# A change to a kernel

A Trainium2 kernel in raw Bass. Each change is traced through the code before it is run; then its result is given, and at the end why.

## The inputs

The reference program's inputs, by name, type and shape:

~~~text
L0_attn_x: float32 [4, 1024, 256]
L0_attn_Wq: float32 [256, 256]
L0_attn_bq: float32 [256]
L0_attn_Wk: float32 [256, 256]
L0_attn_bk: float32 [256]
L0_attn_Wv: float32 [256, 256]
L0_attn_bv: float32 [256]
L0_attn_Wo: float32 [256, 256]
L0_attn_bo: float32 [256]
L0_ffn_Wr: float32 [32, 256]
L0_ffn_U: float32 [32, 256, 16]
L0_ffn_V: float32 [32, 16, 256]
L0_ffn_attr: float32 [32, 32]
L0_ffn_Wa: float32 [1, 32]
L1_attn_Wq: float32 [256, 256]
L1_attn_Wk: float32 [256, 256]
L1_attn_Wv: float32 [256, 256]
L1_attn_Wo: float32 [256, 256]
L1_ffn_weight: float32 [256, 256]
L1_ffn_gamma: float32 [256]
L1_ffn_beta: float32 [256]
L1_ffn_ln_weight: float32 [256]
L1_ffn_ln_bias: float32 [256]
~~~

## The kernel

This version passes the check below. Parts that the changes do not touch are left out, as marked.

~~~python
import concourse.bass as bass
from concourse import mybir
from contextlib import ExitStack
import numpy as np
F32 = mybir.dt.float32
BF16 = mybir.dt.bfloat16
ALU = mybir.AluOpType
ACT = mybir.ActivationFunctionType
AX = mybir.AxisListType
P = 128
B, T, D = 4, 1024, 256
HEADS, DH = 16, 16
NT = T // P
KC = D // P
GH = 4
NG = HEADS // GH
SLOTS, RANK = 32, 16
FF = SLOTS * RANK
FC = FF // P
VA = DH + 1
HC = P // DH
EPS = 1e-5
Q_PARTS = (0, 0, 1, 0, 2, 1)
K_PARTS = (0, 1, 0, 2, 0, 1)
KR = len(Q_PARTS) * DH
KM = KR + 3
BIG = 3.0e38
SCALE = (1.0 / np.sqrt(DH), 1.0 / np.sqrt(T))
BANK = 512
NW = 2 * 2 * KC
W_BANKS, ST_BANKS, PT_SLOTS = 3, 3, 2
STAGES = [(s + b, l) for s in range(0, B, 2) for l in range(2) for b in range(2)]
NS = len(STAGES)
def max_units():
    out = []
    for qb in range(NT):
        for seg in range(1 if qb < 4 else 2):
            w = BANK if seg == 0 and qb >= 4 else (qb % 4 + 1) * P
            n = min(BANK // w, GH)
            out += [(seg, qb, j, n, w, seg == 1 or qb < 4) for j in range(0, GH, n)]
    return out
def exp_units():
    out = []
    for half in range(2):
        for kb in range(4 * half + 4):
            w = BANK - max(kb - 4 * half, 0) * P
            n = min(BANK // w, GH)
            out += [(half, kb, j, n, w) for j in range(0, GH, n)]
    return out
MAXU, EXPU = max_units(), exp_units()
NMX, NEX = len(MAXU), len(EXPU)
PVS = [(half, kb) for half in range(2) for kb in range(4 * half + 4)]
NPV = len(PVS)
PV_LAST = [max(u for u, e in enumerate(EXPU) if e[:2] == hk) for hk in PVS]
PV_FIRST = [min(u for u, e in enumerate(EXPU) if e[:2] == hk) for hk in PVS]
HALF_END = (3, NPV - 1)
def chunk(c):
    return c % 2, c // 4, c // 2 % 2
EMPTIES = {"wz": "act", "xT": "act", "gT": "act", "aT": "act"}
W_KINDS = ("wz", "fold", "xT", "qk", "router", "v", "hU", "gT", "ffn", "later", "max", "rows", "out", "aT", "wo")
def emptier(step):
    return EMPTIES.get(step[0], "dve")
def plan():
    jobs = {}
    def job(eng, step, cost, due, after, lag=60.0):
        jobs[eng, step] = (cost, due, after, lag)
    phase, lead = 170e3, 70e3
    tg = phase / NG
    mm = lambda cols, passes: cols * passes / 2.4 + 4 * passes
    dv = lambda cols: cols / 0.96 + 130
    ac = lambda cols: cols / 1.2 + 175
    PE_LAG = 230.0
    job("pe", ("wz",), 200, 0.0, [], PE_LAG)
    job("act", ("wz",), 300, 0.0, [("pe", ("wz",))])
    job("dve", ("init", 0), 5000, 25e3, [("act", ("wz",))])
    job("pool", ("wmax",), 1000, 0.0, [("dve", ("init", 0))])
    job("dve", ("init", 1), 1500, 27e3, [("pool", ("wmax",))])
    job("pe", ("fold",), 1000, 28e3, [("dve", ("init", 1))], PE_LAG)
    job("dve", ("fold",), 2500, 29e3, [("pe", ("fold",))])
    for k, (b, l) in enumerate(STAGES):
# ... lines 81 to 83 left out
        att = lambda f: t0 + f * phase
        at = lambda f: tp + f * pre
        old = k - 2
        if l == 0:
            job("sp", ("load", k), 2000, at(0), [("sp", ("store", old, h)) for h in range(2)] if old >= 0 else [], 6000.0)
        for i in range(4):
            src = [("sp", ("load", k))] if l == 0 else [("dve", ("wo", old, i))]
            job("dve", ("stats", k, i), 850, at(0.01 * i), src)
        job("dve", ("aggr", k), 1600 + 500 * l, at(0.04), [("dve", ("stats", k, i)) for i in range(4)]
            + ([("dve", ("norm", k - 1, 3))] if k else []))
        job("act", ("sqrt", k), 1600, at(0), [("dve", ("aggr", k))])
        job("dve", ("root", k), 1000, at(0.04), [("act", ("sqrt", k))]
            + ([("dve", ("ffn", k - 1, 3))] if k and STAGES[k - 1][1] else []))
        for i in range(4):
            prev = [("pe", ("xT", k, i - 2))] if i >= 2 else []
            gone = []
            if k:
                gone = [("pe", ("v", k - 1, 3)), ("pe", ("qk", k - 1, NW - 1)), ("pe", ("ffn", k - 1, 3))]
                gone += [("pe", ("hU", k - 1, NT - 1)), ("pe", ("router", k - 1))] if STAGES[k - 1][1] == 0 else []
            job("dve", ("norm", k, i), 820, at(0.05 + 0.01 * i), [("dve", ("root", k))] + prev)
            job("pe", ("xT", k, i), 460, at(0.05 + 0.01 * i), [("dve", ("norm", k, i))] + gone, PE_LAG)
            job("act", ("xT", k, i), ac(512), at(0.05 + 0.01 * i), [("pe", ("xT", k, i))])
        job("pool", ("bias", k), 4600, at(0.1), [("dve", ("norm", k, i)) for i in range(4)] + [("dve", ("fold",))])
        for c in range(NW):
            kind, ot, hf = chunk(c)
            due = at(0.1 + 0.03 * c) if ot == 0 else at(0.5 + 0.05 * (c - 4))
            land = [("sp", ("stack", k, 0))] if ot else ([("sp", ("stack", k - 1, 1))] if k else [])
            job("pe", ("qk", k, c), mm(1024, 4), due, [("act", ("xT", k, 2 * hf + 1))], PE_LAG)
            job("dve", ("qk", k, c), dv(512) * (4 if l == 0 else 1), due,
                [("pe", ("qk", k, c))] + ([("pool", ("third", k, c - 2))] if c > 1 else [("pool", ("third", k - 1, NW - 2 + c))] if k else []))
            job("act", ("first", k, c), 640, due, [("dve", ("qk", k, c))] + land)
            job("pool", ("rest", k, c), 1180, due, [("act", ("first", k, c))])
            job("act", ("second", k, c), 640, due, [("pool", ("rest", k, c))])
            job("pool", ("third", k, c), 1180, due, [("act", ("second", k, c))])
        for ot in range(KC):
            gone = [("pe", ("st", k - 1, 2 * ot + 1, NEX - 1))] if k else []
            job("sp", ("stack", k, ot), 27000, at(0.2) if ot == 0 else at(0.7),
                [("pool", ("third", k, 4 * ot + 3))] + gone, 3000.0)
        xt = [("act", ("xT", k, i)) for i in range(4)]
        if l == 0:
            job("pe", ("router", k), 1700, at(0.22), xt, PE_LAG)
            past = [j for j in range(k) if STAGES[j][1] == 1]
            job("dve", ("router", k), dv(256), at(0.22), [("pe", ("router", k))] + ([("pe", ("later", past[-1], 0))] if past else []))
            done = ("dve", ("router", k))
            held = [("dve", ("hU", j, NT - 1)) for j in range(k) if STAGES[j][1] == 0][-1:]
            for j, cost in enumerate((4000, 4200, 3600)):
                job("dve", ("moe", k, j), cost, at(0.24 + 0.03 * j), [done] + held)
                done = ("dve", ("moe", k, j))
            job("act", ("moe", k), 500, at(0.3), [done])
            job("dve", ("moe", k, 3), 5500, at(0.33), [("act", ("moe", k))])
            for n in range(NT):
                due = at(0.36 + 0.07 * n)
                job("pe", ("hU", k, n), mm(1024, 4), due, xt, PE_LAG)
                job("dve", ("hU", k, n), dv(512), due, [("pe", ("hU", k, n)), ("dve", ("moe", k, 3))]
                    + ([("pe", ("gT", k, n - 2))] if n > 1 else []))
                job("pe", ("gT", k, n), 460, due + 2e3, [("dve", ("hU", k, n))], PE_LAG)
                job("act", ("gT", k, n), ac(512), due + 2e3, [("pe", ("gT", k, n))]
                    + ([("pe", ("ffn", k, n - 2))] if n > 1 else []))
                job("pe", ("ffn", k, n), mm(1024, 4), due + 4e3, [("act", ("gT", k, n))], PE_LAG)
                job("dve", ("ffn", k, n), dv(256), due + 4e3, [("pe", ("ffn", k, n)), ("pool", ("bias", k))])
        else:
            for i in range(4):
                job("pe", ("ffn", k, i), mm(1024, 4), at(0.35 + 0.1 * i), xt + [("dve", ("fold",))], PE_LAG)
                job("dve", ("ffn", k, i), 2 * dv(256), at(0.35 + 0.1 * i), [("pe", ("ffn", k, i)), ("pool", ("bias", k))])
        gone = [("pe", ("pv", k - 1, NG - 1, NPV - 1))] if k else []
        for i in range(4):
            job("pe", ("v", k, i), mm(1024, 4), att(-0.02), xt + gone, PE_LAG)
            job("dve", ("v", k, i), 2 * dv(256), att(-0.02), [("pe", ("v", k, i))])
        if l == 1:
            for n in range(5, -1, -1):
                gated = [("dve", ("moe", j, 3)) for j in range(k) if STAGES[j][1] == 0]
                job("pool", ("suffix", k, n), 770, att(0.0), [("dve", ("v", k, i)) for i in range(4)] + gated
                    + ([("pool", ("suffix", k, n + 1))] if n < 5 else []))
            past = [j for j in range(k) if STAGES[j][1] == 1]
            for n in range(NT - 1, -1, -1):
                job("pe", ("later", k, n), mm(544 if n < 7 else 272, 4), att(0.03 + 0.01 * (7 - n)),
                    [("dve", ("v", k, i)) for i in range(4)] + ([("pool", ("suffix", k, n))] if n < 6 else []), PE_LAG)
                job("dve", ("later", k, n), dv(272), att(0.03 + 0.01 * (7 - n)), [("pe", ("later", k, n))]
                    + ([("pool", ("ev", past[-1], NG - 1))] if past else []))
        for g in range(NG):
            gs = t0 + g * tg
            for i, (seg, qb, j, n, wd, diag) in enumerate(MAXU):
                due = gs - tg + 0.8 * tg * i / NMX
                job("pe", ("max", k, g, i), mm(n * wd, 1) + 60 * n * diag, due, [("sp", ("stack", k, g // 2))], PE_LAG)
                before = ("rows", k, g - 1) if g else (("rows", k - 1, NG - 1) if k else None)
                job("dve", ("max", k, g, i), dv(n * wd), due, [("pe", ("max", k, g, i))]
                    + ([("dve", ("split",) + before[1:])] if before else []))
            last = [("dve", ("max", k, g, i)) for i in range(NMX)]
            job("dve", ("split", k, g), 1100 + 400 * l, gs - 0.2 * tg, last + ([("dve", before)] if before else [])
                + ([("pool", ("ev", past[-1], g))] if l and past else []))
            job("pe", ("rows", k, g), 60, -1.0, [("dve", ("split", k, g))], PE_LAG)
            sent = [("act", ("send",) + before[1:])] if before else []
            job("dve", ("rows", k, g), 230, -1.0, [("pe", ("rows", k, g))] + sent)
            gone = [("pe", ("st", k - 1, g, NEX - 1))] if k else []
            job("act", ("send", k, g), 100, -1.0, [("dve", ("rows", k, g))] + gone, 3500.0)
            if l == 1:
                job("act", ("e", k, g), 200, gs - 0.1 * tg, [("dve", ("split", k, g))])
                used = [("dve", ("out", k, g - 1, t)) for t in range(2)] if g else (
                    [("dve", ("out", past[-1], NG - 1, t)) for t in range(2)] if past else [])
# ... lines 183 to 185 left out
            for u, (half, kb, j, n, w) in enumerate(EXPU):
                due = gs + tg * u / NEX
                ordinal = (k * NG + g) * NEX + u
                free = []
                if ordinal >= ST_BANKS:
                    o = ordinal - ST_BANKS
                    free = [("act", ("exp", o // NEX // NG, o // NEX % NG, o % NEX))]
                job("pe", ("st", k, g, u), mm(n * w, 1) + 60 * n * (kb >= 4 * half), due, [("act", ("send", k, g))] + free, PE_LAG)
                v = PVS.index((half, kb))
                free = []
                if u == PV_FIRST[v]:
                    o = (k * NG + g) * NPV + v - PT_SLOTS
                    free = [("pe", ("pv", o // NPV // NG, o // NPV % NG, o % NPV))] if o >= 0 else []
                job("act", ("exp", k, g, u), ac(n * w), due, [("pe", ("st", k, g, u))] + free)
            for v, (half, kb) in enumerate(PVS):
                due = gs + tg * PV_LAST[v] / NEX - 500
                cols = BANK - max(kb - 4 * half, 0) * P
                free = []
                if kb == 0 and m + half >= 2:
                    o = m + half - 2
                    free = [("act", ("ocopy", o // 2 // NG, o // 2 % NG, o % 2))]
                job("pe", ("pv", k, g, v), mm(cols, 4) + 60, due, [("act", ("exp", k, g, PV_LAST[v]))] + free
                    + ([("dve", ("v", k, i)) for i in range(4)] if g == 0 and v == 0 else []), PE_LAG)
            for t in range(2):
                due = gs + tg * PV_LAST[HALF_END[t]] / NEX
                o = m + t - 2
                free = [("pe", ("out", o // 2 // NG, o // 2 % NG, o % 2))] if o >= 0 else []
                job("act", ("ocopy", k, g, t), ac(512), due - 600, [("pe", ("pv", k, g, HALF_END[t]))] + free)
                job("pe", ("out", k, g, t), 460, due, [("act", ("ocopy", k, g, t))], PE_LAG)
                gone = [("pe", ("aT", k - 1, 2 * t + i)) for i in range(2)] if k and g == 0 else []
                job("dve", ("out", k, g, t), 1250 + 1000 * l, due, [("pe", ("out", k, g, t))] + gone
                    + ([("pool", ("ev", k, g))] if l else []))
        for i in range(4):
            due = att(1.0) + 400 * i
            job("pe", ("aT", k, i), 460, due, [("dve", ("out", k, NG - 1, i // 2))], PE_LAG)
            o = (k, i - 2) if i > 1 else (k - 1, i + 2)
            job("act", ("aT", k, i), ac(512), due, [("pe", ("aT", k, i))] + ([("pe", ("wo",) + o)] if o[0] >= 0 else []))
            job("pe", ("wo", k, i), mm(1024, 4), due, [("act", ("aT", k, i))], PE_LAG)
            added = [("dve", ("ffn", k, n)) for n in range(NT if l == 0 else 4)]
            job("dve", ("wo", k, i), dv(512), due, [("pe", ("wo", k, i))] + added)
            if l == 1 and i % 2:
                job("sp", ("store", k, i // 2), 1200, due, [("dve", ("wo", k, i))], 4500.0)
    for eng, step in list(jobs):
        if eng == "pe" and step[0] in W_KINDS:
# ... lines 230 to 233 left out
def run_plan(jobs):
    engines = ("pe", "act", "dve", "pool", "sp")
    order = {e: [] for e in engines}
    clock = dict.fromkeys(engines, 0.0)
    left, ready, blocks = {}, {e: {} for e in engines}, {}
    for key, (cost, due, after, lag) in jobs.items():
# ... lines 240 to 248 left out
    def bank_free():
        if len(banks) < W_BANKS:
            return 0.0
        return emptied.get(banks[-W_BANKS])
# ... lines 253 to 271 left out
        start, e, step = best
        cost, due, after, lag = jobs[e, step]
# ... lines 274 to 277 left out
        if step[0] in W_KINDS:
# ... lines 279 to 290 left out
ORDER, PLANNED, ENDS = plan()
BANK_USES = [s for s in ORDER["pe"] if s[0] in W_KINDS]
PLACE = {s: i for i, s in enumerate(BANK_USES)}
TURN = {}
# ... lines 295 to 297 left out
    def __init__(self, sem, per=1, step=1):
        self.sem, self.per, self.step = sem, per, step
    def upto(self, k, n):
        return self.sem, (k * self.per + n) * self.step
def build(nc, a, out):
    ctx = ExitStack()
    with ctx:
        def sb(name, shape, dt=F32):
            return ctx.enter_context(nc.sbuf_tensor(name, shape, dt))
        def sem(name):
            return ctx.enter_context(nc.semaphore(name))
        QS = sb("QS", [P, HEADS * T], BF16)
        KS = sb("KS", [P, HEADS * T], BF16)
        parts = sb("parts", [P, 3, 2, T], BF16)
        PT = sb("PT", [P, PT_SLOTS, GH, BANK])
        x = sb("x", [P, 2, NT, D])
        xn = sb("xn", [P, 2, 2, D])
        xT = sb("xT", [P, KC, T])
        rope_b = sb("rope_b", [P, BANK])
        proj = sb("proj", [P, 2, BANK])
# ... lines 318 to 326 left out
        OT = sb("OT", [P, 2, BANK])
        attn = sb("attn", [P, NT, D])
        attnT = sb("attnT", [P, 2, KC, 2 * P])
        mxa = sb("mxa", [P, GH, NT])
        mxb = sb("mxb", [P, GH, 4])
# ... lines 332 to 353 left out
        ones = sb("ones", [P, P])
        w = {n: sb("w_" + n, [P, KC, D]) for n in ("q0", "k0", "v0", "o0", "q1", "k1", "v1", "o1", "f1")}
        w_r = sb("w_r", [P, KC, SLOTS])
        w_u = sb("w_u", [P, KC, FF])
        w_v = sb("w_v", [P, FC, D])
        cos = sb("cos", [P, T])
        sin = sb("sin", [P, T])
        bcol = sb("bcol", [P, 2, KC])
        lncol = sb("lncol", [P, 2, KC])
        brow = sb("brow", [P, 3, D])
        wmax = sb("wmax", [P, 2])
        lnb_wide = later_v[:, 0:2, :, :].rearrange("p h n v -> p (h n v)")[:, 0:KC * P].rearrange("p (c n) -> p c n", c=KC)
        const_row = later_v[:, 2:4, :, :].rearrange("p h n v -> p (h n v)")[:, 0:D]
        gamma_row = later_v[:, 8:10, :, :].rearrange("p h n v -> p (h n v)")[:, 0:D]
        attrT = later_v[0:SLOTS, 10, :, :].rearrange("p n v -> p (n v)")[:, 0:SLOTS]
        waB = later_v[0:SLOTS, 11, :, :].rearrange("p n v -> p (n v)")[:, 0:P]
        sign_low = later_v[:, 4:8, :, :].rearrange("p h n v -> p (h n v)")[:, 0:KC * D].rearrange("p (c n) -> p c n", c=KC)
        WB = ctx.enter_context(nc.psum_tensor("WB", [P, W_BANKS * BANK], F32))
        ST = ctx.enter_context(nc.psum_tensor("ST", [P, ST_BANKS * BANK], F32))
        O = ctx.enter_context(nc.psum_tensor("O", [P, 2 * BANK], F32))
        w_in = {n: sem("w_in_" + n) for n in ("first", "qk", "rest")}
        const_ok, pool_c, ones_ok = sem("const_ok"), sem("pool_c"), sem("ones_ok")
        awb_ok, wmx, wmx_all, folded = sem("awb_ok"), sem("wmx"), sem("wmx_all"), sem("folded")
        dve_chain, o_zero, wide_ok = sem("dve_chain"), sem("o_zero"), sem("wide_ok")
        bank_full = sem("bank_full")
        bank_empty = {"act": sem("bank_empty_act"), "dve": sem("bank_empty_dve")}
        x_in = [Signal(sem(f"x_in{s}"), step=16) for s in range(2)]
        y_out = [Signal(sem(f"y_out{s}"), 2, step=16) for s in range(2)]
        stats_ok = Signal(sem("stats_ok"), 4)
        veps_ok = Signal(sem("veps_ok"))
        root = Signal(sem("root"))
        normed = Signal(sem("normed"), NT)
        biased = Signal(sem("biased"))
        part1, rest1, part2, part3 = (Signal(sem(n), NW) for n in ("part1", "rest1", "part2", "part3"))
        stacked = [Signal(sem(f"stacked{o}"), 12, step=16) for o in range(KC)]
        moe_logits = Signal(sem("moe_logits"))
        moe_exp = Signal(sem("moe_exp"))
        suffix_ok = Signal(sem("suffix_ok"), 6)
        negmax_parts = Signal(sem("negmax_parts"), NG)
        negmax_in = Signal(sem("negmax_in"), NG, step=16)
        st_full = Signal(sem("st_full"), NG * NEX)
        exp_done = Signal(sem("exp_done"), NG * NEX)
        pv_done = Signal(sem("pv_done"), NG * NPV)
        o_copied = Signal(sem("o_copied"), NG * 2)
        clip_ready = Signal(sem("clip_ready"), NG)
        e_ready = Signal(sem("e_ready"), NG)
        ev_ready = Signal(sem("ev_ready"), NG)
        def bank_of(step):
            i = PLACE[step] % W_BANKS
            return WB[:, i * BANK:(i + 1) * BANK]
        def full(step):
            return bank_full, PLACE[step] + 1
        def empty(step):
            e = emptier(step)
            return bank_empty[e], TURN[e][step] + 1
        def second(k):
            return sum(l for _, l in STAGES[:k])
        def first(k):
            return k - second(k)
        def loads_before(k):
            return sum(1 for j in range(k % 2, k, 2) if STAGES[j][1] == 0)
        def stores_before(k):
            return sum(1 for j in range(k % 2, k, 2) if STAGES[j][1] == 1)
        block = ctx.enter_context(nc.Block())
        loads = {n: 0 for n in w_in}
        @block.sync
        def _(sp):
            def load(stage, dst, src):
                sp.dma_start(dst, src).then_inc(w_in[stage], 16)
                loads[stage] += 1
            def load_weight(stage, n):
                load(stage, w[n][:, :, :], a["w_" + n].rearrange("(c p) n -> p c n", p=P))
            def load_x(k):
                b = STAGES[k][0]
                if k >= 2:
                    sp.wait_ge(*y_out[k % 2].upto(stores_before(k), 0))
                sp.dma_start(x[:, k % 2, :, :], a["x"][b:b + 1].rearrange("o (n p) d -> p (o n) d", p=P)).then_inc(x_in[k % 2].sem, 16)
            def send_stack(k, ot):
                sp.wait_ge(*part3.upto(k, NW // 2 * (ot + 1)))
                sp.wait_ge(*part2.upto(k, NW // 2 * (ot + 1)))
                sp.wait_ge(*part1.upto(k, NW // 2 * (ot + 1)))
                if k:
                    sp.wait_ge(*st_full.upto(k - 1, (2 * ot + 2) * NEX))
                for term in range(len(Q_PARTS)):
                    for stack, kind, which in ((QS, 0, Q_PARTS), (KS, 1, K_PARTS)):
                        sp.dma_start(stack[term * DH:(term + 1) * DH, ot * HC * T:(ot + 1) * HC * T],
                                     parts[:, which[term], kind, :]).then_inc(stacked[ot].sem, 16)
            def store(k, h):
                sp.wait_ge(*empty(("wo", k, 2 * h + 1)))
                b = STAGES[k][0]
                sp.dma_start(out[b:b + 1, h * (T // 2):(h + 1) * (T // 2)].rearrange("o (n p) d -> p (o n) d", p=P),
                             x[:, k % 2, h * (NT // 2):(h + 1) * (NT // 2), :]).then_inc(y_out[k % 2].sem, 16)
            run = {"load": load_x, "stack": send_stack, "store": store}
            for s in ORDER["sp"]:
                run[s[0]](*s[1:])
                if s == ("load", 0):
                    load("first", attrT, a["attrT"])
                    load("first", waB, a["waB"])
                    load("first", bcol[:, :, :], a["bcol"])
                    load("first", lncol[:, :, :], a["lncol"])
                    load_weight("qk", "q0")
                    load_weight("qk", "k0")
                    load("qk", cos[:, :], a["cos"])
                    load("qk", sin[:, :], a["sin"])
                    load("rest", w_r[:, :, :], a["w_r"].rearrange("(c p) n -> p c n", p=P))
                    load("rest", w_u[:, :, :], a["w_u"].rearrange("(c p) n -> p c n", p=P))
# ... lines 460 to 466 left out
            for s in range(2):
                sp.wait_ge(*y_out[s].upto(stores_before(NS + s), 0))
        W_IN = {n: 16 * c for n, c in loads.items()}
        @block.gpsimd
        def _(pool):
# ... lines 472 to 491 left out
            def largest_weight():
                pool.wait_ge(wmx, 1)
                pool.partition_all_reduce(wmax[:, 1:2], wmax[:, 0:1], P, bass.bass_isa.ReduceOp.max).then_inc(wmx_all, 1)
            def bias(k):
                pool.wait_ge(*normed.upto(k, NT))
                pool.wait_ge(folded, 1)
                xs = x[:, k % 2, :, :]
                row = brow[:, 1 if STAGES[k][1] == 0 else 2, :].unsqueeze(1).broadcast_to([P, NT, D])
                pool.tensor_tensor(xs, xs, row, ALU.add).then_inc(biased.sem, 1)
            def first_rest(k, c):
                kind, ot, hf = chunk(c)
                pool.wait_ge(*part1.upto(k, c + 1))
                pool.tensor_tensor(proj[:, c % 2, :], proj[:, c % 2, :], parts[:, 0, kind, hf * BANK:(hf + 1) * BANK],
                                   ALU.subtract).then_inc(rest1.sem, 1)
            def third_part(k, c):
                kind, ot, hf = chunk(c)
                tok = slice(hf * BANK, (hf + 1) * BANK)
                pool.wait_ge(*part2.upto(k, c + 1))
                pool.tensor_tensor(parts[:, 2, kind, tok], proj[:, c % 2, :], parts[:, 1, kind, tok],
                                   ALU.subtract).then_inc(part3.sem, 1)
            def suffix_sum(k, n):
                if n == 5:
                    pool.wait_ge(*empty(("v", k, 3)))
                    if second(k):
                        past = max(j for j in range(k) if STAGES[j][1] == 1)
                        pool.wait_ge(*full(("later", past, 0)))
                else:
                    pool.wait_ge(*suffix_ok.upto(second(k), 5 - n))
                before = Vaug[:, 7, :] if n == 5 else suffix[:, n + 1, :]
                pool.tensor_tensor(suffix[:, n, :], before, Vaug[:, n + 1, :], ALU.add).then_inc(suffix_ok.sem, 1)
            def later_terms(k, g):
                pool.wait_ge(*e_ready.upto(second(k), g + 1))
                pool.wait_ge(*empty(("later", k, 0)))
                if g:
                    pool.wait_ge(*empty(("out", k, g - 1, 1)))
                elif second(k):
                    past = max(j for j in range(k) if STAGES[j][1] == 1)
                    pool.wait_ge(*empty(("out", past, NG - 1, 1)))
                pool.tensor_tensor(ev[:, :, :], later_v[:, g * GH:(g + 1) * GH, :, :].rearrange("p h n v -> p (h n) v"),
                                   e_all[:, g, :].unsqueeze(2).broadcast_to([P, GH * NT, VA]), ALU.mult).then_inc(ev_ready.sem, 1)
            run = {"wmax": largest_weight, "bias": bias, "rest": first_rest, "third": third_part,
                   "suffix": suffix_sum, "ev": later_terms}
            for s in ORDER["pool"]:
                run[s[0]](*s[1:])
        CONST_OK, POOL_C = 6, 7
        @block.scalar
        def _(act):
            def gate_exp():
                act.wait_ge(*full(("wz",)))
                act.activation(awb[:, :], bank_of(("wz",))[:, 0:SLOTS], ACT.Exp, scale=-1.0).then_inc(bank_empty["act"], 1)
            def square_root(k):
                l = STAGES[k][1]
                act.wait_ge(*veps_ok.upto(k, 1))
                act.activation(std[:, 0:l + 1, :], veps[:, 0:l + 1, :], ACT.Sqrt).then_inc(root.sem, 1)
            def tokens_turned(k, i):
                act.wait_ge(*full(("xT", k, i)))
                act.activation(xT[:, :, i * 256:(i + 1) * 256], bank_of(("xT", k, i)).rearrange("p (c t) -> p c t", c=KC),
                               ACT.Copy).then_inc(bank_empty["act"], 1)
            def first_part(k, c):
                kind, ot, hf = chunk(c)
                act.wait_ge(*empty(("qk", k, c)))
                if c == 4:
                    act.wait_ge(*stacked[0].upto(k, 12))
                if c == 0 and k:
                    act.wait_ge(*stacked[1].upto(k - 1, 12))
                act.activation(parts[:, 0, kind, hf * BANK:(hf + 1) * BANK], proj[:, c % 2, :], ACT.Copy).then_inc(part1.sem, 1)
            def second_part(k, c):
                kind, ot, hf = chunk(c)
                act.wait_ge(*rest1.upto(k, c + 1))
                act.activation(parts[:, 1, kind, hf * BANK:(hf + 1) * BANK], proj[:, c % 2, :], ACT.Copy).then_inc(part2.sem, 1)
            def gates(k):
                act.wait_ge(*moe_logits.upto(first(k), 1))
                act.activation(r2[:, :, :], r1[:, :, :], ACT.Exp).then_inc(moe_exp.sem, 1)
            def hidden_turned(k, n):
                act.wait_ge(*full(("gT", k, n)))
                if n >= 2:
                    act.wait_ge(*full(("ffn", k, n - 2)))
                elif first(k):
                    past = max(j for j in range(k) if STAGES[j][1] == 0)
                    act.wait_ge(*full(("ffn", past, NT - 2 + n)))
                act.activation(ghT[:, n % 2, :, :], bank_of(("gT", k, n)).rearrange("p (c t) -> p c t", c=FC),
                               ACT.Copy).then_inc(bank_empty["act"], 1)
            def send_maxima(k, g):
                act.wait_ge(*empty(("rows", k, g)))
                if k:
                    act.wait_ge(*st_full.upto(k - 1, (g + 1) * NEX))
                act.dma_start(QS[KR:KM, g * GH * T:(g + 1) * GH * T], nmT[0:3 * GH * NT, :]).then_inc(negmax_in.sem, 16)
            def later_scale(k, g):
                act.wait_ge(*clip_ready.upto(second(k), g + 1))
                act.activation(e_all[:, g, :], e_all[:, g, :], ACT.Exp, scale=float(SCALE[1])).then_inc(e_ready.sem, 1)
            def exponentials(k, g, u):
                half, kb, j, n, wd = EXPU[u]
                v = PVS.index((half, kb))
                s = (k * NG + g) * NEX + u
                act.wait_ge(*st_full.upto(0, s + 1))
                q = (k * NG + g) * NPV + v
                if u == PV_FIRST[v] and q >= PT_SLOTS:
                    act.wait_ge(*pv_done.upto(0, q - PT_SLOTS + 1))
                src = ST[:, s % ST_BANKS * BANK:s % ST_BANKS * BANK + n * wd].rearrange("p (h q) -> p h q", h=n)
                act.activation(PT[:, q % PT_SLOTS, j:j + n, 0:wd], src, ACT.Exp,
                               scale=float(SCALE[STAGES[k][1]])).then_inc(exp_done.sem, 1)
            def outputs_copied(k, g, t):
                m = 2 * g + t
                act.wait_ge(*pv_done.upto(k, g * NPV + HALF_END[t] + 1))
                if k or g:
                    o = (k, g - 1, t) if g else (k - 1, NG - 1, t)
                    act.wait_ge(*full(("out",) + o))
                act.activation(OT[:, t, :], O[:, t * BANK:(t + 1) * BANK], ACT.Copy).then_inc(o_copied.sem, 1)
            def attention_turned(k, i):
                act.wait_ge(*full(("aT", k, i)))
                if i >= 2:
                    act.wait_ge(*full(("wo", k, i - 2)))
                elif k:
                    act.wait_ge(*full(("wo", k - 1, i + 2)))
                act.activation(attnT[:, i % 2, :, :], bank_of(("aT", k, i)).rearrange("p (c t) -> p c t", c=KC),
                               ACT.Copy).then_inc(bank_empty["act"], 1)
            run = {"wz": gate_exp, "sqrt": square_root, "xT": tokens_turned, "first": first_part, "second": second_part,
# ... lines 609 to 613 left out
        def _(dve):
            links = [0]
            def link(ins):
                links[0] += 1
                ins.then_inc(dve_chain, 1)
                dve.wait_ge(dve_chain, links[0])
# ... lines 620 to 637 left out
            def fold():
                dve.wait_ge(*full(("fold",)))
                ins = dve.tensor_tensor(const_row, bank_of(("fold",))[:, 0:D], gamma_row, ALU.mult)
                ins.then_inc(emptied, 1)
                dve.wait_ge(*empty(("fold",)))
                dve.tensor_tensor(brow[:, 2, :], const_row, brow[:, 2, :], ALU.add)
                for c in range(KC):
                    ins = dve.scalar_tensor_tensor(w["f1"][:, c, :], w["f1"][:, c, :], lncol[:, 0, c:c + 1], gamma_row,
                                                   ALU.mult, ALU.mult)
                ins.then_inc(folded, 1)
            def row_statistics(k, i):
                if STAGES[k][1] == 0:
                    dve.wait_ge(*x_in[k % 2].upto(loads_before(k), 1))
                else:
                    dve.wait_ge(*empty(("wo", k - 2, i)))
                for n in (2 * i, 2 * i + 1):
                    ins = dve.bn_stats(stats[:, n, :], x[:, k % 2, n, :])
                ins.then_inc(stats_ok.sem, 1)
# ... lines 656 to 669 left out
            def row_scales(k):
                l = STAGES[k][1]
                dve.wait_ge(*root.upto(k, 1))
                if k and STAGES[k - 1][1] == 1:
                    dve.wait_ge(*empty(("ffn", k - 1, 3)))
                r, s2, v2 = rstd[:, 0:l + 1, :], std[:, 0:l + 1, :], veps[:, 0:l + 1, :]
                link(dve.reciprocal(r, s2))
                link(dve.tensor_tensor(s2, r, r, ALU.mult))
                link(dve.tensor_tensor(s2, s2, v2, ALU.mult))
                link(dve.tensor_scalar(s2, s2, -0.5, 1.5, ALU.mult, ALU.add))
                link(dve.tensor_tensor(r, r, s2, ALU.mult))
            def normalise(k, i):
                if i >= 2:
                    dve.wait_ge(*full(("xT", k, i - 2)))
                elif k:
                    dve.wait_ge(*full(("xT", k - 1, i + 2)))
                for j in range(2):
                    n = 2 * i + j
                    dve.tensor_scalar(xn[:, i % 2, j, :], x[:, k % 2, n, :], mv[:, n, 0:1], rstd[:, 0, n:n + 1],
                                      ALU.subtract, ALU.mult).then_inc(normed.sem, 1)
# ... lines 690 to 712 left out
            def router(k):
                dve.wait_ge(*full(("router", k)))
                if second(k):
                    past = max(j for j in range(k) if STAGES[j][1] == 1)
                    dve.wait_ge(*full(("later", past, 0)))
                dve.tensor_copy(sc[:, :, :], bank_of(("router", k))[:, 0:NT * SLOTS].rearrange("p (n s) -> p n s", n=NT)
                                ).then_inc(emptied, 1)
            row = lambda ap: ap.unsqueeze(2).broadcast_to([P, NT, SLOTS])
            best, runner_up = top8[:, :, 0], top8[:, :, 1]
            def gating(k, j):
# ... lines 723 to 741 left out
                elif j == 2:
# ... lines 743 to 745 left out
                    link(dve.tensor_tensor(mask, r1[:, :, :], r2[:, :, :], ALU.add))
                    dve.tensor_tensor(r1[:, :, :], sc[:, :, :], row(best), ALU.subtract).then_inc(moe_logits.sem, 1)
                else:
                    if first(k) == 0:
# ... lines 750 to 761 left out
            def hidden(k, n):
                dve.wait_ge(*full(("hU", k, n)))
                if n >= 2:
                    dve.wait_ge(*full(("gT", k, n - 2)))
                elif first(k):
                    past = max(j for j in range(k) if STAGES[j][1] == 0)
                    dve.wait_ge(*full(("gT", past, NT - 2 + n)))
                dve.tensor_tensor(gh[:, n % 2, :].rearrange("p (s r) -> p s r", s=SLOTS),
                                  bank_of(("hU", k, n)).rearrange("p (s r) -> p s r", s=SLOTS),
                                  r2[:, n, :].unsqueeze(2).broadcast_to([P, SLOTS, RANK]), ALU.mult).then_inc(emptied, 1)
# ... lines 772 to 798 left out
            def later_sums(k, n):
                dve.wait_ge(*full(("later", k, n)))
                if n == NT - 1 and second(k):
                    dve.wait_ge(*ev_ready.upto(second(k), 0))
                dve.tensor_copy(later_v[:, :, n, :], bank_of(("later", k, n))[:, 0:HEADS * VA].rearrange("p (h c) -> p h c", h=HEADS)
                                ).then_inc(emptied, 1)
            def row_maxima(k, g, i):
                seg, qb, j, n, wd, _ = MAXU[i]
                dve.wait_ge(*full(("max", k, g, i)))
                bank = bank_of(("max", k, g, i))[:, 0:n * wd].rearrange("p (h k) -> p h k", h=n)
                dst = mxa[:, j:j + n, qb:qb + 1] if seg == 0 else mxb[:, j:j + n, qb - 4:qb - 3]
                dve.tensor_reduce(dst, bank, AX.X, ALU.max).then_inc(emptied, 1)
# ... lines 811 to 825 left out
            def maxima_turned(k, g):
                bank = bank_of(("rows", k, g)).bitcast(BF16)
                dve.wait_ge(*full(("rows", k, g)))
                if k or g:
                    dve.wait_ge(*negmax_in.upto(k, g))
                dve.tensor_copy(nmT[0:3 * GH * NT, :], bank[0:3 * GH * NT, 0:P]).then_inc(emptied, 1)
# ... lines 832 to 850 left out
            def attention_added(k, i):
                dve.wait_ge(*full(("wo", k, i)))
                xs = x[:, k % 2, 2 * i:2 * i + 2, :]
                dve.tensor_tensor(xs, bank_of(("wo", k, i)).rearrange("p (n d) -> p n d", n=2), xs, ALU.add).then_inc(emptied, 1)
# ... lines 855 to 862 left out
        def _(pe):
            def bank_for(step):
                i = PLACE[step]
                if i >= W_BANKS:
                    pe.wait_ge(*empty(BANK_USES[i - W_BANKS]))
                return bank_of(step)
            def accumulate(dst, pairs):
                for i, (lhsT, rhs) in enumerate(pairs):
                    mm = pe.matmul(dst, lhsT, rhs, start=(i == 0), stop=(i == len(pairs) - 1))
                return mm
            def tokens(weight, n):
                return [(xT[:, c, n * P:(n + 1) * P], weight[:, c, :]) for c in range(KC)]
            def weight(k, kind):
                return w[kind + str(STAGES[k][1])]
            def gate_logits():
                pe.wait_ge(w_in["first"], W_IN["first"])
                pe.matmul(bank_for(("wz",))[:, 0:SLOTS], waB, attrT, start=True, stop=True).then_inc(bank_full, 1)
            def fold():
                bank = bank_for(("fold",))
                pe.wait_ge(wide_ok, 1)
                accumulate(bank[:, 0:D], [(lnb_wide[:, c, :], w["f1"][:, c, :]) for c in range(KC)]).then_inc(bank_full, 1)
            def turn_tokens(k, i):
                bank = bank_for(("xT", k, i))
                if k == 0 and i == 0:
                    pe.wait_ge(const_ok, CONST_OK)
                pe.wait_ge(*normed.upto(k, 2 * i + 2))
                for c in range(KC):
                    for n in range(2):
                        mm = pe.transpose(bank[:, (2 * c + n) * P:(2 * c + n + 1) * P], xn[:, i % 2, n, c * P:(c + 1) * P], ident[:, :])
                mm.then_inc(bank_full, 1)
            def project(k, c):
                kind, ot, hf = chunk(c)
                bank = bank_for(("qk", k, c))
                if k == 0 and c == 0:
                    pe.wait_ge(w_in["qk"], W_IN["qk"])
                pe.wait_ge(*empty(("xT", k, 2 * hf + 1)))
                accumulate(bank, [(weight(k, "qk"[kind])[:, i, ot * P:(ot + 1) * P], xT[:, i, hf * BANK:(hf + 1) * BANK])
                                  for i in range(KC)]).then_inc(bank_full, 1)
            def route(k):
                bank = bank_for(("router", k))
                if k == 0:
                    pe.wait_ge(w_in["rest"], W_IN["rest"])
                pe.wait_ge(*empty(("xT", k, 3)))
                for n in range(NT):
                    mm = accumulate(bank[:, n * SLOTS:(n + 1) * SLOTS], tokens(w_r, n))
                mm.then_inc(bank_full, 1)
            def value(k, i):
                bank = bank_for(("v", k, i))
                if k == 0 and i == 0:
                    pe.wait_ge(w_in["rest"], W_IN["rest"])
                pe.wait_ge(*empty(("xT", k, 3)))
                for n in range(2):
                    mm = accumulate(bank[:, n * D:(n + 1) * D], tokens(weight(k, "v"), 2 * i + n))
                mm.then_inc(bank_full, 1)
            def hidden(k, n):
                bank = bank_for(("hU", k, n))
                if k == 0 and n == 0:
                    pe.wait_ge(w_in["rest"], W_IN["rest"])
                pe.wait_ge(*empty(("xT", k, 3)))
                accumulate(bank, tokens(w_u, n)).then_inc(bank_full, 1)
            def turn_hidden(k, n):
                bank = bank_for(("gT", k, n))
                pe.wait_ge(*empty(("hU", k, n)))
                for c in range(FC):
                    mm = pe.transpose(bank[:, c * P:(c + 1) * P], gh[:, n % 2, c * P:(c + 1) * P], ident[:, :])
                mm.then_inc(bank_full, 1)
            def feed_forward(k, i):
                bank = bank_for(("ffn", k, i))
                if STAGES[k][1] == 0:
                    pe.wait_ge(*empty(("gT", k, i)))
                    accumulate(bank[:, 0:D], [(ghT[:, i % 2, c, :], w_v[:, c, :]) for c in range(FC)]).then_inc(bank_full, 1)
                    return
                pe.wait_ge(folded, 1)
                pe.wait_ge(*empty(("xT", k, 3)))
                for n in range(2):
                    mm = accumulate(bank[:, n * D:(n + 1) * D], tokens(w["f1"], 2 * i + n))
                mm.then_inc(bank_full, 1)
            def later_sums(k, n):
                bank = bank_for(("later", k, n))[:, 0:HEADS * VA]
                pe.wait_ge(*empty(("v", k, 3)))
                pairs = [(strict[:, :], Vaug[:, n, :])]
                if n == 6:
                    pairs += [(ones[:, :], Vaug[:, 7, :])]
                elif n < 6:
                    pe.wait_ge(*suffix_ok.upto(second(k), 6 - n))
                    pairs += [(ones[:, :], suffix[:, n, :])]
                accumulate(bank, pairs).then_inc(bank_full, 1)
            def max_unit(k, g, i):
                seg, qb, j, n, wd, diag = MAXU[i]
                bank = bank_for(("max", k, g, i))
                if i == 0:
                    pe.wait_ge(*stacked[g // 2].upto(k, 12))
                for q in range(n):
                    h = (g * GH + j + q) * T
                    mm = pe.matmul(bank[:, q * wd:(q + 1) * wd], QS[0:KR, h + qb * P:h + (qb + 1) * P],
                                   KS[0:KR, h + seg * BANK:h + seg * BANK + wd], start=True, stop=not diag)
                    if diag:
                        mm = pe.matmul(bank[:, (q + 1) * wd - P:(q + 1) * wd], identb[:, :], negmask[:, :], start=False, stop=True)
                mm.then_inc(bank_full, 1)
            def turn_maxima(k, g):
                bank = bank_for(("rows", k, g)).bitcast(BF16)
                pe.wait_ge(*negmax_parts.upto(k, g + 1))
                pe.transpose(bank[0:3 * GH * NT, 0:P], nmp[:, :, :].rearrange("p a c -> p (a c)"), identb[:, :]).then_inc(bank_full, 1)
            def scores(k, g, u):
                half, kb, j, n, wd = EXPU[u]
                s = (k * NG + g) * NEX + u
                if u == 0:
                    pe.wait_ge(*negmax_in.upto(k, g + 1))
# ... lines 971 to 977 left out
                for i in range(n):
                    h = (g * GH + j + i) * T
                    mm = pe.matmul(ST[:, o + i * wd:o + (i + 1) * wd], KS[0:KM, h + kb * P:h + (kb + 1) * P],
                                   QS[0:KM, h + q0:h + q0 + wd], start=True, stop=not cut)
                    if cut:
                        mm = pe.matmul(ST[:, o + i * wd:o + i * wd + P], identb[:, :], negmaskT[:, :], start=False, stop=True)
                mm.then_inc(st_full.sem, 1)
            def weighted_values(k, g, v):
                half, kb = PVS[v]
                pe.wait_ge(*exp_done.upto(k, g * NEX + PV_LAST[v] + 1))
                if kb == 0:
                    if k or g:
                        pe.wait_ge(*o_copied.upto(k, 2 * g + half - 1))
                    else:
# ... lines 992 to 994 left out
                slot = ((k * NG + g) * NPV + v) % PT_SLOTS
                cols = BANK - max(kb - 4 * half, 0) * P
                for j in range(GH):
                    h = g * GH + j
                    mm = pe.matmul(O[32 * j:32 * j + VA, (half + 1) * BANK - cols:(half + 1) * BANK], Vaug[:, kb, h * VA:(h + 1) * VA],
                                   PT[:, slot, j, 0:cols], start=(kb == 0), stop=(kb == 4 * half + 3), tile_position=(0, 32 * j))
                mm.then_inc(pv_done.sem, 1)
            def turn_outputs(k, g, t):
                bank = bank_for(("out", k, g, t))
                pe.wait_ge(*o_copied.upto(k, 2 * g + t + 1))
                for n in range(4):
                    mm = pe.transpose(bank[:, n * P:(n + 1) * P], OT[:, t, n * P:(n + 1) * P], ident[:, :])
                mm.then_inc(bank_full, 1)
            def turn_attention(k, i):
                bank = bank_for(("aT", k, i))
                pe.wait_ge(*empty(("out", k, NG - 1, i // 2)))
                for c in range(KC):
                    for n in range(2):
                        mm = pe.transpose(bank[:, (2 * c + n) * P:(2 * c + n + 1) * P], attn[:, 2 * i + n, c * P:(c + 1) * P], ident[:, :])
                mm.then_inc(bank_full, 1)
            def attention_out(k, i):
                bank = bank_for(("wo", k, i))
                pe.wait_ge(*empty(("aT", k, i)))
                for n in range(2):
                    mm = accumulate(bank[:, n * D:(n + 1) * D],
                                    [(attnT[:, i % 2, c, n * P:(n + 1) * P], weight(k, "o")[:, c, :]) for c in range(KC)])
                mm.then_inc(bank_full, 1)
            run = {"wz": gate_logits, "fold": fold, "xT": turn_tokens, "qk": project, "router": route, "v": value, "hU": hidden,
                   "gT": turn_hidden, "ffn": feed_forward, "later": later_sums, "max": max_unit, "rows": turn_maxima,
                   "st": scores, "pv": weighted_values, "out": turn_outputs, "aT": turn_attention, "wo": attention_out}
            for s in ORDER["pe"]:
                run[s[0]](*s[1:])
def tables():
    half = DH // 2
    inv = (np.float32(1.0) / np.power(np.float32(10000.0), np.arange(half, dtype=np.float32) / np.float32(half))).astype(np.float32)
    freqs = np.arange(T, dtype=np.float32)[None, :] * inv[:, None]
    cos = np.repeat(np.cos(freqs), HC, axis=0).astype(np.float32)
    sin = np.repeat(np.sin(freqs), HC, axis=0).astype(np.float32)
    return np.concatenate([cos, cos]), np.concatenate([sin, -sin])
def columns(*vectors):
    return np.stack([v.reshape(KC, P).T for v in vectors], axis=1)
def kernel(**inputs):
    import concourse.bacc as _bacc
    from concourse.bass_utils import run_bass_kernel_spmd as _run
    i = {n: np.asarray(v) for n, v in inputs.items()}
    cols = np.arange(D).reshape(KC, HC, DH // 2, 2).transpose(0, 3, 2, 1).ravel()
    cos, sin = tables()
    arrays = {
        "x": i["L0_attn_x"],
        "w_q0": i["L0_attn_Wq"][cols].T, "w_k0": i["L0_attn_Wk"][cols].T,
        "w_v0": i["L0_attn_Wv"].T, "w_o0": i["L0_attn_Wo"].T,
        "w_q1": i["L1_attn_Wq"][:, cols], "w_k1": i["L1_attn_Wk"][:, cols], "w_v1": i["L1_attn_Wv"], "w_o1": i["L1_attn_Wo"],
        "w_f1": i["L1_ffn_weight"].T,
        "bcol": columns(i["L0_attn_bq"][cols], i["L0_attn_bk"][cols]),
        "lncol": columns(i["L1_ffn_ln_weight"], i["L1_ffn_ln_bias"]),
        "bv": i["L0_attn_bv"], "bo": i["L0_attn_bo"],
        "w_r": i["L0_ffn_Wr"].T,
        "w_u": i["L0_ffn_U"].transpose(1, 0, 2).reshape(D, FF),
        "w_v": i["L0_ffn_V"].reshape(FF, D),
        "attrT": i["L0_ffn_attr"].T, "waB": np.tile(i["L0_ffn_Wa"].T, (1, P)),
        "gamma": i["L1_ffn_gamma"], "beta": i["L1_ffn_beta"],
        "cos": cos, "sin": sin,
    }
    nc = _bacc.Bacc("TRN2", target_bir_lowering=False, num_devices=1, dynamic_dma_scratch_size=256)
    feeds, aps = {}, {}
    for n, v in arrays.items():
        v = np.ascontiguousarray(v)
        feeds[f"in_{n}"] = v
        aps[n] = nc.dram_tensor(f"in_{n}", v.shape, mybir.dt.from_np(v.dtype), kind="ExternalInput").ap()
    out = nc.dram_tensor("out", (B, T, D), F32, kind="ExternalOutput").ap()
# ... lines 1065 to 1068 left out
~~~

## The check

Each version is built for the chip and then run in the instruction-level simulator with its race detector on. The run must end, and the outputs must be finite and agree with the reference within bounds. A version can fail by a data race, a semaphore race, a deadlock, NaN or inf, wrong values, a read of memory that it has not written, or a refusal by the build. The simulator fills memory that was never written with NaN and refuses most reads of bytes that still belong to an earlier tile.

## Change 1, to the kernel above

~~~diff
--- before.py
+++ after.py
@@ -29,6 +29,7 @@
 BANK = 512
 NW = 2 * 2 * KC
 W_BANKS, ST_BANKS, PT_SLOTS = 3, 3, 2
+LANES = 6
 STAGES = [(s + b, l) for s in range(0, B, 2) for l in range(2) for b in range(2)]
 NS = len(STAGES)
 def max_units():
@@ -107,7 +108,7 @@
         for c in range(NW):
             kind, ot, hf = chunk(c)
             due = at(0.1 + 0.03 * c) if ot == 0 else at(0.5 + 0.05 * (c - 4))
-            land = [("sp", ("stack", k, 0))] if ot else ([("sp", ("stack", k - 1, 1))] if k else [])
+            land = [("sp", ("stack", k, g)) for g in (0, 1)] if ot else ([("sp", ("stack", k - 1, g)) for g in (2, 3)] if k else [])
             job("pe", ("qk", k, c), mm(1024, 4), due, [("act", ("xT", k, 2 * hf + 1))], PE_LAG)
             job("dve", ("qk", k, c), dv(512) * (4 if l == 0 else 1), due,
                 [("pe", ("qk", k, c))] + ([("pool", ("third", k, c - 2))] if c > 1 else [("pool", ("third", k - 1, NW - 2 + c))] if k else []))
@@ -115,10 +116,10 @@
             job("pool", ("rest", k, c), 1180, due, [("act", ("first", k, c))])
             job("act", ("second", k, c), 640, due, [("pool", ("rest", k, c))])
             job("pool", ("third", k, c), 1180, due, [("act", ("second", k, c))])
-        for ot in range(KC):
-            gone = [("pe", ("st", k - 1, 2 * ot + 1, NEX - 1))] if k else []
-            job("sp", ("stack", k, ot), 27000, at(0.2) if ot == 0 else at(0.7),
-                [("pool", ("third", k, 4 * ot + 3))] + gone, 3000.0)
+        for g in range(NG):
+            gone = [("pe", ("st", k - 1, g, NEX - 1))] if k else []
+            job("sp", ("stack", k, g), 13500, at(0.2 + 0.1 * g) if g < 2 else at(0.5 + 0.1 * g),
+                [("pool", ("third", k, 4 * (g // 2) + 3))] + gone, 2500.0)
         xt = [("act", ("xT", k, i)) for i in range(4)]
         if l == 0:
             job("pe", ("router", k), 1700, at(0.22), xt, PE_LAG)
@@ -164,7 +165,7 @@
             gs = t0 + g * tg
             for i, (seg, qb, j, n, wd, diag) in enumerate(MAXU):
                 due = gs - tg + 0.8 * tg * i / NMX
-                job("pe", ("max", k, g, i), mm(n * wd, 1) + 60 * n * diag, due, [("sp", ("stack", k, g // 2))], PE_LAG)
+                job("pe", ("max", k, g, i), mm(n * wd, 1) + 60 * n * diag, due, [("sp", ("stack", k, g))], PE_LAG)
                 before = ("rows", k, g - 1) if g else (("rows", k - 1, NG - 1) if k else None)
                 job("dve", ("max", k, g, i), dv(n * wd), due, [("pe", ("max", k, g, i))]
                     + ([("dve", ("split",) + before[1:])] if before else []))
@@ -385,7 +386,7 @@
         normed = Signal(sem("normed"), NT)
         biased = Signal(sem("biased"))
         part1, rest1, part2, part3 = (Signal(sem(n), NW) for n in ("part1", "rest1", "part2", "part3"))
-        stacked = [Signal(sem(f"stacked{o}"), 12, step=16) for o in range(KC)]
+        lane = [Signal(sem(f"stack_lane{i}"), 16, step=16) for i in range(LANES)]
         moe_logits = Signal(sem("moe_logits"))
         moe_exp = Signal(sem("moe_exp"))
         suffix_ok = Signal(sem("suffix_ok"), 6)
@@ -428,16 +429,24 @@
                 if k >= 2:
                     sp.wait_ge(*y_out[k % 2].upto(stores_before(k), 0))
                 sp.dma_start(x[:, k % 2, :, :], a["x"][b:b + 1].rearrange("o (n p) d -> p (o n) d", p=P)).then_inc(x_in[k % 2].sem, 16)
-            def send_stack(k, ot):
+            def send_stack(k, g):
+                ot, hh = g // 2, g % 2 * 32
                 sp.wait_ge(*part3.upto(k, NW // 2 * (ot + 1)))
                 sp.wait_ge(*part2.upto(k, NW // 2 * (ot + 1)))
                 sp.wait_ge(*part1.upto(k, NW // 2 * (ot + 1)))
                 if k:
-                    sp.wait_ge(*st_full.upto(k - 1, (2 * ot + 2) * NEX))
+                    sp.wait_ge(*st_full.upto(k - 1, (g + 1) * NEX))
+                n = 0
                 for term in range(len(Q_PARTS)):
                     for stack, kind, which in ((QS, 0, Q_PARTS), (KS, 1, K_PARTS)):
-                        sp.dma_start(stack[term * DH:(term + 1) * DH, ot * HC * T:(ot + 1) * HC * T],
-                                     parts[:, which[term], kind, :]).then_inc(stacked[ot].sem, 16)
+                        for par in range(2):
+                            turn = lane[n % LANES]
+                            if k or g or n >= LANES:
+                                sp.wait_ge(*turn.upto(k, 4 * g + n // LANES))
+                            src = parts[par * 64 + hh:par * 64 + hh + 32, which[term], kind, :]
+                            row = term * DH + par * (DH // 2)
+                            sp.dma_start(stack[row:row + DH // 2, g * GH * T:(g + 1) * GH * T], src).then_inc(turn.sem, 16)
+                            n += 1
             def store(k, h):
                 sp.wait_ge(*empty(("wo", k, 2 * h + 1)))
                 b = STAGES[k][0]
@@ -551,9 +560,11 @@
                 kind, ot, hf = chunk(c)
                 act.wait_ge(*empty(("qk", k, c)))
                 if c == 4:
-                    act.wait_ge(*stacked[0].upto(k, 12))
+                    for turn in lane:
+                        act.wait_ge(*turn.upto(k, 8))
                 if c == 0 and k:
-                    act.wait_ge(*stacked[1].upto(k - 1, 12))
+                    for turn in lane:
+                        act.wait_ge(*turn.upto(k, 0))
                 act.activation(parts[:, 0, kind, hf * BANK:(hf + 1) * BANK], proj[:, c % 2, :], ACT.Copy).then_inc(part1.sem, 1)
             def second_part(k, c):
                 kind, ot, hf = chunk(c)
@@ -951,7 +962,8 @@
                 seg, qb, j, n, wd, diag = MAXU[i]
                 bank = bank_for(("max", k, g, i))
                 if i == 0:
-                    pe.wait_ge(*stacked[g // 2].upto(k, 12))
+                    for turn in lane:
+                        pe.wait_ge(*turn.upto(k, 4 * g + 4))
                 for q in range(n):
                     h = (g * GH + j + q) * T
                     mm = pe.matmul(bank[:, q * wd:(q + 1) * wd], QS[0:KR, h + qb * P:h + (qb + 1) * P],
@@ -1028,8 +1040,8 @@
     half = DH // 2
     inv = (np.float32(1.0) / np.power(np.float32(10000.0), np.arange(half, dtype=np.float32) / np.float32(half))).astype(np.float32)
     freqs = np.arange(T, dtype=np.float32)[None, :] * inv[:, None]
-    cos = np.repeat(np.cos(freqs), HC, axis=0).astype(np.float32)
-    sin = np.repeat(np.sin(freqs), HC, axis=0).astype(np.float32)
+    cos = np.tile(np.repeat(np.cos(freqs), GH, axis=0), (2, 1)).astype(np.float32)
+    sin = np.tile(np.repeat(np.sin(freqs), GH, axis=0), (2, 1)).astype(np.float32)
     return np.concatenate([cos, cos]), np.concatenate([sin, -sin])
 def columns(*vectors):
     return np.stack([v.reshape(KC, P).T for v in vectors], axis=1)
@@ -1037,7 +1049,7 @@
     import concourse.bacc as _bacc
     from concourse.bass_utils import run_bass_kernel_spmd as _run
     i = {n: np.asarray(v) for n, v in inputs.items()}
-    cols = np.arange(D).reshape(KC, HC, DH // 2, 2).transpose(0, 3, 2, 1).ravel()
+    cols = np.arange(D).reshape(KC, 2, GH, DH // 2, 2).transpose(0, 4, 1, 3, 2).ravel()
     cos, sin = tables()
     arrays = {
         "x": i["L0_attn_x"],
~~~

### Trace

1. Hunks in order.
   - `LANES = 6` is a new constant.
   - Plan: `land` now names stacks by group: 0,1 of stage k, or 2,3 of stage k-1.
   - Plan: four `("stack", k, g)` jobs replace two per stage, gated by `st` of group g.
   - Plan: `max` depends on `("stack", k, g)`.
   - Semaphores: two `stacked` become six `lane`, 16 counts of 16 per stage.
   - `send_stack(k, g)`: 24 DMAs, each from 32 partitions of `parts` to 8 rows by 4096 columns of `QS` or `KS`.
   - `first_part`: waits on all lanes at c==4 and at c==0.
   - `max_unit`: waits on all lanes at `4 * g + 4`.
   - `tables`: `cos` and `sin` rows are reordered.
   - `kernel`: `cols` is reordered.

2. Plan names. `g` inside the `land` comprehensions is local to them. The loop `for g in range(NG)` ends before the later `for g in range(NG)` rebinds it. `gone` is rebuilt before `v` uses it. All printed users of a stack job (`land`, `max`) carry the new range 0..3. Lines 81 to 83, 183 to 185 and 230 to 233 are left out; nothing is assumed about them.

3. Lane arithmetic. There are 6 terms, 2 stacks and 2 `par` values, so 24 DMAs per call. With n % 6 each lane gets 4 per call and 16 per stage, matching `Signal(..., 16, step=16)`.
   - k=0, g=0: n=0..5 issue without a wait, one per lane. n=6 waits lane 0 for `upto(0, 1)` = 16, exactly DMA n=0. n=23 waits lane 5 for 3*16 = 48, after n=5, 11 and 17.
   - k=0, g=1, n=0: waits `upto(0, 4)` = 64, all four of g=0 on lane 0.
   - k=3, g=2, n=13: lane 1, (48+8+2)*16 = 928. Earlier DMAs on that lane: 3*16 + 2*4 + 2 = 58, and 58*16 = 928.
   - k=7, g=3, n=23: (112+12+3)*16 = 2032, and the lane ends at 2048.

   Each wait equals the total of all earlier increments on its lane.

4. Can a lane wait be met by another DMA's partial increments? The Trainium skill's DMA page warns that two DMAs in flight on one semaphore may fill each other's count. Step 3 has SP wait for the full earlier total before each further DMA on a lane, so at most one is in flight per lane. A count at or above any multiple of 16 therefore means that many whole DMAs have landed. This also holds if SP has moved on when PE looks.

5. Does SP run the stacks in ascending (k, g)? The lane totals need that; a swap would leave SP waiting for its own later DMAs.
   - (k,0) against (k,1): both need `third(k,3)`. Group 0 also needs `st(k-1,0)` and group 1 `st(k-1,1)`. Group 1's `st` units follow in the planned due times, and dues are `at(0.2)` and `at(0.3)`.
   - (k,2) against (k,3): dues `at(0.7)` and `at(0.8)`, same form.
   - (k,1) against (k,2): stack 2 needs `third(k,7)`, behind `first(k,7)`, whose `land` names stacks 0 and 1.
   - (k+1,0) against (k,3): `first(k+1,3)` names stacks 2 and 3 of stage k.

   Across those pairs the edges force the order. Within a pair it rests on readiness and due both favouring the lower group; the selection code in `run_plan` is partly left out. No printed fact makes the higher group earlier. This is a residual risk, not a finding.

6. Deadlock by a wait without a job edge? `send_stack` waits part1, part2 and part3 up to 4*(ot+1). The job has `third(k, 4*(g//2)+3)`: 3 for g=0,1 and 7 for g=2,3. The `st_full.upto(k - 1, (g + 1) * NEX)` wait has the edge `st(k-1, g, NEX-1)`. ACT at c==4 waits 8 per lane, which is stacks 0 and 1; at c==0 it waits `upto(k, 0)`, all 16 of each earlier stage. PE waits `4 * g + 4`, stacks through g. Each has a direct edge or follows through the order of step 5.

7. `parts` overwritten under a DMA? `first_part(k,4)` writes part 0 after all lanes reach 8, so all 48 reads by stacks 0 and 1 are done. Part 1 follows `rest1`, and part 2 follows `part2`, so both inherit that wait. At c==0 of stage k the same holds for stacks 2 and 3 of k-1. In the other direction SP waits all three part signals before reading. Closed.

8. `QS`/`KS` overwritten under PE? Stack (1,0) may start once `st_full` reaches NEX. PE may then be reading group 1, columns 4096..8191, while the DMA writes 0..4095: disjoint. Readers of group 0 are its `st` matmuls and the `max` matmuls. The latter precede `st` through `rows`, `send` and `negmax_in`, and PE matmuls complete in order, as the Trainium skill's tensor engine page states. Old writes to the same bytes come from the same n and therefore the same lane, already waited for. Rows end at 5*16 + 8 + 8 = 96 = KR, so `send_maxima`'s rows 96..98 are untouched.

9. Are all rows 0..95 written before `max(k,g,0)`? For each term `row` is term*16 and term*16+8, eight rows each, in both stacks. All 24 DMAs are covered by `4 * g + 4` on six lanes: g=0 gives 64, four DMAs a lane; g=3 gives 256. The first `max` reads therefore meet no unwritten row. `scores` follows `max` through the same chain.

10. DMA shape. Source is [32, 1024], 32768 elements; destination [8, 4096], 32768. Row-major, source partition 4*pair+head at t has flat index pair*4096 + head*1024 + t, which is destination row pair, column head*1024+t. The destination's last dimension stays inside its partition, so the page's warning on partition steps in later dimensions does not apply. The source starts at 0, 32, 64 or 96, and both sides are BF16, so there is no cast. Legal on SP.

11. Layout values. New `cols` orders (c, parity, half-group, pair, head of 4), so partition = par*64 + hh*32 + pair*4 + head. The original column is ((2c+hh)*4+head)*16 + 2*pair + par. For g=3, par=1: ot=1, source 96..127, heads 12..15, destination columns 12288..16383. `scores` and `max_unit` use h = (g*GH+j)*T, which agrees. Row par*8+pair is the same for Q and K, so the dot product is preserved.

12. Rotary tables. `np.repeat(..., 4)` on 8 rows gives 32, and the tile gives 64, doubled by the concatenation to 128. Partition 37 (hh=1, pair=1, head=1) takes repeated row 5, pair 1: correct. The partner of p is p±64 with the same pair and head, as before; `projected` is left out, but parity remains the outermost split. The `bcol` biases use the same `cols`, and all four Q/K weights are permuted alike.

13. Weighing. No access lacks an ordering wait, and the layout agrees across weights, bias, tables and stacks. The riskiest new access is stack (k,0) writing `QS` and `KS` while stage k-1 still attends; `sp.wait_ge(*st_full.upto(k - 1, (g + 1) * NEX))` closes it. The lane reuse is closed by `sp.wait_ge(*turn.upto(k, 4 * g + n // LANES))`. The order of two stacks in the unseen part of the planner remains the main doubt. The forecast is a pass.

Verdict before the run: it passes the check (chance of passing: 88 in 100).

### Result

The version passed the check.

## Why change 1 passed

A near version failed with a semaphore race:

~~~text
SemaphoreRace: SP (I-88) waits for semaphore $129 stacked0 >= 16, which can be met by SP (I-79) (incremented it to 16) and also by SP (I-86) (incremented it to 128): on hardware the wait may pass after either.
~~~

From that version to this one:

~~~diff
--- before.py
+++ after.py
@@ -30,5 +30,5 @@
 NW = 2 * 2 * KC
 W_BANKS, ST_BANKS, PT_SLOTS = 3, 3, 2
-IN_FLIGHT = 8
+LANES = 6
 STAGES = [(s + b, l) for s in range(0, B, 2) for l in range(2) for b in range(2)]
 NS = len(STAGES)
@@ -387,5 +387,5 @@
         biased = Signal(sem("biased"))
         part1, rest1, part2, part3 = (Signal(sem(n), NW) for n in ("part1", "rest1", "part2", "part3"))
-        stacked = [Signal(sem(f"stacked{g}"), 24, step=16) for g in range(NG)]
+        lane = [Signal(sem(f"stack_lane{i}"), 16, step=16) for i in range(LANES)]
         moe_logits = Signal(sem("moe_logits"))
         moe_exp = Signal(sem("moe_exp"))
@@ -440,10 +440,11 @@
                 for term in range(len(Q_PARTS)):
                     for stack, kind, which in ((QS, 0, Q_PARTS), (KS, 1, K_PARTS)):
-                        if n >= IN_FLIGHT:
-                            sp.wait_ge(*stacked[g].upto(k, n - IN_FLIGHT + 1))
                         for par in range(2):
+                            turn = lane[n % LANES]
+                            if k or g or n >= LANES:
+                                sp.wait_ge(*turn.upto(k, 4 * g + n // LANES))
                             src = parts[par * 64 + hh:par * 64 + hh + 32, which[term], kind, :]
                             row = term * DH + par * (DH // 2)
-                            sp.dma_start(stack[row:row + DH // 2, g * GH * T:(g + 1) * GH * T], src).then_inc(stacked[g].sem, 16)
+                            sp.dma_start(stack[row:row + DH // 2, g * GH * T:(g + 1) * GH * T], src).then_inc(turn.sem, 16)
                             n += 1
             def store(k, h):
@@ -560,9 +561,9 @@
                 act.wait_ge(*empty(("qk", k, c)))
                 if c == 4:
-                    for g in range(2):
-                        act.wait_ge(*stacked[g].upto(k, 24))
+                    for turn in lane:
+                        act.wait_ge(*turn.upto(k, 8))
                 if c == 0 and k:
-                    for g in range(2, NG):
-                        act.wait_ge(*stacked[g].upto(k - 1, 24))
+                    for turn in lane:
+                        act.wait_ge(*turn.upto(k, 0))
                 act.activation(parts[:, 0, kind, hf * BANK:(hf + 1) * BANK], proj[:, c % 2, :], ACT.Copy).then_inc(part1.sem, 1)
             def second_part(k, c):
@@ -962,5 +963,6 @@
                 bank = bank_for(("max", k, g, i))
                 if i == 0:
-                    pe.wait_ge(*stacked[g].upto(k, 24))
+                    for turn in lane:
+                        pe.wait_ge(*turn.upto(k, 4 * g + 4))
                 for q in range(n):
                     h = (g * GH + j + q) * T
~~~

The place most likely to break is SP limiting its DMAs through a semaphore that later DMAs also raise. `sp.wait_ge(*turn.upto(k, 4 * g + n // LANES))` closes it. Before each reuse of a lane, SP waits for the full total of every earlier DMA on that lane. At k=0, g=0, n=6 it waits for 16, and only n=0 has raised lane 0.

The near version waited `stacked[g].upto(k, n - IN_FLIGHT + 1)` at n=8. That asks for 16 while eight DMAs that raise `stacked0` have been issued. The message says so: SP (I-88) waits for >= 16, which I-79 (to 16) or I-86 (to 128) can meet; 128 is 8 times 16.

The message gives the rule that decides the case: different increments with no order between them must not be able to meet one wait. The Trainium skill's DMA page gives the hardware reason: DMAs complete in parts and not in issue order.

In the near version that wait only limited the DMAs in flight. ACT and PE waited for all 24, so wrong data on a chip is unlikely from this wait alone; not run.

The trace in hindsight. The forecast was right. Steps 3 and 4 decided it: at most one DMA is in flight per lane. Recounted: 24 DMAs over 6 lanes is 4 per call and 16 per stage; (48+8+2)*16 = 928; (112+12+3)*16 = 2032, and the lane ends at 2048.

Step 5 rested on left-out lines of `run_plan` for the order of two stacks within a pair. The run finished, which settles that doubt for this build. Step 12 leaned on the left-out `projected`; the agreeing outputs settle it.

To carry over. When one queue limits its own DMAs by a semaphore wait, check that the wait asks for the sum of all increments issued so far on that semaphore, except those ordered after the increments it counts. If fewer are asked for while others, not so ordered, are in flight, use one semaphore per in-flight slot.
